# A change to a kernel

A Trainium2 kernel in raw Bass. Each change is traced through the code before it is run; then its result is given, and at the end why.

## The inputs

From the reference program:

~~~python
kernel_name = 'mk_seq_postln_d1_jaxref_r8_3b742f'
~~~

The reference program's inputs, by name, type and shape:

~~~text
L0_attn_x: float32 [2, 1024, 128]
L0_attn_W_q: float32 [128, 128]
L0_attn_W_k: float32 [128, 128]
L0_attn_W_v: float32 [128, 128]
L0_attn_W_o: float32 [128, 128]
L0_attn_gn_weight: float32 [128]
L0_attn_gn_bias: float32 [128]
L0_ffn_gate_w: float32 [8, 128]
L0_ffn_expert_bias: float32 [8]
L0_ffn_w1: float32 [8, 128, 352]
L0_ffn_w2: float32 [8, 352, 128]
L0_ffn_w3: float32 [8, 128, 352]
~~~

## The kernel

This version passes the check below.

~~~python
import numpy as np
import concourse.bass as bass
from concourse import mybir
from contextlib import ExitStack
B, T, D = 2, 1024, 128
H, DH = 16, 8
NE, TOPK, HID = 8, 2, 352
EPS = 1e-5
P = 128
C = 64
NG = 4
HG = H // NG
PAIRS = T // P
TILES = T * TOPK // P + NE - 1
SLOTS = TILES * P
NT = B * TILES
HC = (HID + P - 1) // P
HP = HC * P
_CONST = [("causal", NG * HG * C), ("ydecay", C), ("kdecay", 2 * D), ("sdecay", 2), ("headsel", HG), ("blockdiag", D),
          ("headmean", D), ("ident", P), ("before", P), ("ones", P), ("rank_e", NE * PAIRS), ("tilestart", NE * NE),
          ("tileid", TILES * NE), ("half", PAIRS)]
COL, _at = {}, 0
for _name, _n in _CONST:
    COL[_name] = (_at, _at + _n)
    _at += _n
NCONST = _at
def shape_constants():
    c = np.zeros((P, NCONST), np.float64)
    def put(name, a):
        c[:, COL[name][0]:COL[name][1]] = np.asarray(a, np.float64).reshape(a.shape[0], -1)
    gamma = 1.0 - 2.0 ** (-5.0 - np.arange(H))
    p = np.arange(P)
    s = p % C
    t = np.arange(C)
    g = gamma.reshape(1, NG, HG, 1)
    put("causal", np.where(t[None, None, None, :] >= s[:, None, None, None], g ** (-(s[:, None, None, None] + 1.0)), 0.0))
    head = p // DH
    put("ydecay", gamma[head][:, None] ** (t[None, :] + 1.0) / np.sqrt(DH))
    k0 = np.where(p[:, None] < C, gamma[head][None, :] ** (C - 1.0 - p[:, None]), 0.0)
    k1 = gamma[head][None, :] ** (2 * C - 1.0 - p[:, None])
    put("kdecay", np.stack([k0, k1], 1))
    put("sdecay", np.stack([gamma[head] ** C, gamma[head] ** (2 * C)], 1))
    put("headsel", (head % HG)[:, None] == np.arange(HG)[None, :])
    same = (head[:, None] == head[None, :]).astype(np.float64)
    put("blockdiag", same)
    put("headmean", same / DH)
    put("ident", np.eye(P))
    put("before", p[:, None] < p[None, :])
    put("ones", np.ones((P, P)))
    put("rank_e", np.broadcast_to(NE - np.arange(NE, dtype=float)[None, None, :], (P, PAIRS, NE)))
    put("tilestart", np.broadcast_to(P * np.arange(NE, dtype=float)[None, None, :], (P, NE, NE)))
    put("tileid", np.broadcast_to(np.arange(TILES, dtype=float)[None, :, None], (P, TILES, NE)))
    put("half", np.full((P, PAIRS), -0.5))
    return c.astype(np.float32)
def retention_moe_kernel(nc, x_tok, x_T, wqT, wkT, wvT, woT, gnw, gnb, gateT, ebias, w1, w2, w3, const, out):
    f32, i32 = mybir.dt.float32, mybir.dt.int32
    ALU = mybir.AluOpType
    ACT = mybir.ActivationFunctionType
    AX = mybir.AxisListType.X
    routed = [nc.dram_tensor(f"routed_rows{b}", [SLOTS, D], f32, kind="Internal").ap() for b in range(B)]
    answers = [nc.dram_tensor(f"expert_rows{b}", [SLOTS, D], f32, kind="Internal").ap() for b in range(B)]
    ctx = ExitStack()
    with ctx:
        def sb(name, shape, dt=f32):
            return ctx.enter_context(nc.sbuf_tensor(name, shape, dt))
        def sem(name):
            return ctx.enter_context(nc.semaphore(name))
        cst = sb("cst", [P, NCONST])
        def const_of(name, rows=P):
            return cst[0:rows, COL[name][0]:COL[name][1]]
        causal = const_of("causal").rearrange("p (g n) -> p g n", g=NG)
        ydecay, kdecay = const_of("ydecay"), const_of("kdecay").rearrange("p (j n) -> p j n", j=2)
        sdecay, headsel = const_of("sdecay"), const_of("headsel")
        blockdiag, headmean, ident = const_of("blockdiag"), const_of("headmean"), const_of("ident")
        wq_s, wk_s, wv_s, wo_s = (sb(n, [P, D]) for n in ("wq_s", "wk_s", "wv_s", "wo_s"))
        gate_s = sb("gate_s", [P, NE])
        gn_s = sb("gn_s", [P, 2])
        eb_s = sb("eb_s", [P, NE])
        w1_s, w3_s = sb("w1_s", [P, NE * HID]), sb("w3_s", [P, NE * HID])
        w2_s = sb("w2_s", [P, NE * HC * D])
        xres = sb("xres", [P, B * PAIRS, D])
        zeros = sb("zeros", [P, D])
        warm = sb("warm", [P, 512], mybir.dt.bfloat16)
        xT_all = sb("xT_all", [P, B * T])
        xt = sb("xt", [P, 2, P])
        qT, kT = sb("qT", [P, 2, P]), sb("kT", [P, 2, P])
        qx = sb("qx", [P, 2, HG, P])
        vx = sb("vx", [P, 2, H * 32])
        kd = sb("kd", [P, 2, 2, D])
        att = sb("att", [P, 2, NG, HG * C])
        um = sb("um", [P, 2, D])
        s0, s1 = sb("s0", [P, 2, D]), sb("s1", [P, 2, D])
        yT = sb("yT", [P, T])
        ystats = sb("ystats", [P, PAIRS, 6])
        gn = sb("gn", [P, 12])
        yn = sb("yn", [P, T])
        z = sb("z", [P, PAIRS, D])
        x1 = sb("x1", [P, B * PAIRS, D])
        x1T = sb("x1T", [P, PAIRS, P])
        lstats, lmv = sb("lstats", [P, PAIRS, 6]), sb("lmv", [P, PAIRS, 2])
        lvar, lrstd = sb("lvar", [P, PAIRS]), sb("lrstd", [P, PAIRS])
        rt = {n: sb("rt_" + n, [P, PAIRS, NE]) for n in ("d", "ex", "sc", "key", "eq", "oh1", "oh2", "w")}
        r8 = {n: sb("r8_" + n, [P, PAIRS]) for n in ("mx", "sum", "rc", "m", "f", "tot", "nt", "te", "ts", "off", "sl")}
        prob = sb("prob", [P, TOPK, PAIRS])
        ohe = sb("ohe", [P, NE, PAIRS])
        cum = sb("cum", [P, NE * PAIRS + 1])
        pos = sb("pos", [P, NE, PAIRS])
        gtt = sb("gtt", [P, NE, NE])
        tcmp, tsum = sb("tcmp", [1, TILES, NE]), sb("tsum", [1, TILES])
        slot = sb("slot", [P, B, TOPK, PAIRS], i32)
        expert = sb("expert", [1, NT], i32)
        xs = sb("xs", [P, B, TOPK, PAIRS, D])
        xg, xgT = sb("xg", [P, 2, D]), sb("xgT", [P, 2, P])
        act_s, hid = sb("act_s", [P, 2, HID]), sb("hid", [P, 2, HP])
        hT = sb("hT", [P, 2, HP])
        yo = sb("yo", [P, 2, D])
        bank = [ctx.enter_context(nc.psum_tensor(f"bank{i}", [P, 512], f32)) for i in range(8)]
        s_in = sem("s_in")
        warm_zero = sem("warm_zero")
        s_xres = sem("s_xres")
        s_moew = sem("s_moew")
        s_zero = sem("s_zero")
        s_blank = sem("s_blank")
        s_xT = sem("s_xT")
        xt_done = sem("xt_done")
        qkv_done = sem("qkv_done")
        proj_done = sem("proj_done")
        projev_done = sem("projev_done")
        kd_done = sem("kd_done")
        scores_done = sem("scores_done")
        att_done = sem("att_done")
        u_done = sem("u_done")
        um_done = sem("um_done")
        st_done = sem("st_done")
        y_done = sem("y_done")
        yev_done = sem("yev_done")
        yst_done = sem("yst_done")
        dch = sem("dch")
        gnst = sem("gnst")
        gnpe = sem("gnpe")
        var_ready = sem("var_ready")
        rstd_done = sem("rstd_done")
        gnab_done = sem("gnab_done")
        yn_done = sem("yn_done")
        o_done = sem("o_done")
        x1_done = sem("x1_done")
        x1t_pe = sem("x1t_pe")
        x1t_done = sem("x1t_done")
        logit_done = sem("logit_done")
        d_done = sem("d_done")
        exp_done = sem("exp_done")
        oh_done = sem("oh_done")
        rank_done = sem("rank_done")
        prob_done = sem("prob_done")
        slot_done = sem("slot_done")
        xs_done = sem("xs_done")
        scat_done = [sem(f"scat_done{b}") for b in range(B)]
        xg_loaded = [sem("xg_loaded0"), sem("xg_loaded1")]
        t1_done = sem("t1_done")
        xgT_done = sem("xgT_done")
        gate_done = sem("gate_done")
        up_done = sem("up_done")
        silu_done = sem("silu_done")
        hid_done = sem("hid_done")
        t2_done = sem("t2_done")
        hT_done = sem("hT_done")
        down_done = sem("down_done")
        yo_done = sem("yo_done")
        yo_stored = [sem("yo_stored0"), sem("yo_stored1")]
        gath_done = [sem(f"gath_done{b}") for b in range(B)]
        var2_ready = sem("var2_ready")
        rstd2_done = sem("rstd2_done")
        out_ready = sem("out_ready")
        stored = sem("stored")
        N_IN = 10 * 16
        HALF = PAIRS // 2
        block = ctx.enter_context(nc.Block())
        def bcast(ap, n):
            return ap.unsqueeze(2).broadcast_to([ap.shape[0], ap.shape[1], n])
        def vdiag(u):
            v = vx[:, u, :]
            step = v.ap[-1][0]
            return bass.AP(v.tensor, v.offset, [v.ap[0], [P * step, NG], [(32 + DH) * step, HG], [step, DH]])
        @block.sync
        def _(sp):
            for dst, src in ((wq_s, wqT), (wk_s, wkT), (wv_s, wvT)):
                sp.dma_start(dst[:, :], src).then_inc(s_in, 16)
            sp.dma_start(xt[:, :, :].rearrange("p n t -> p (n t)"), x_T[:, 0:2 * P]).then_inc(s_in, 16)
            sp.dma_start(cst[:, :], const).then_inc(s_in, 16)
            for dst, src in ((wo_s, woT), (gate_s, gateT), (eb_s, ebias)):
                sp.dma_start(dst[:, :], src).then_inc(s_in, 16)
            sp.dma_start(gn_s[:, 0:1], gnw).then_inc(s_in, 16)
            sp.dma_start(gn_s[:, 1:2], gnb).then_inc(s_in, 16)
            sp.dma_start(xT_all[:, :], x_T).then_inc(s_xT, 16)
            sp.dma_start(xres[:, :, :], x_tok.rearrange("(n p) d -> p n d", p=P)).then_inc(s_xres, 16)
            def load_tile(b, n, u, reuse=True):
                if reuse:
                    sp.wait_ge(t1_done, b * TILES + n - 1)
                sp.dma_start(xg[:, u, :], routed[b][bass.ds(n * P, P), :]).then_inc(xg_loaded[u], 16)
            def store_tile(b, n, u):
                sp.wait_ge(yo_done, b * TILES + n + 1)
                sp.dma_start(answers[b][bass.ds(n * P, P), :], yo[:, u, :]).then_inc(yo_stored[u], 16)
            LAG = TILES % 2 + 4
            for b in range(B):
                sp.wait_ge(scat_done[b], 16 * TOPK * PAIRS)
                u0 = b * TILES % 2
                for n in range(LAG):
                    load_tile(b, n, (u0 + n) % 2, b > 0 or n > 1)
                    if b:
                        store_tile(b - 1, TILES - LAG + n, (TILES - LAG + n) % 2)
                with sp.Fori(0, (TILES - LAG) // 2) as i:
                    for w in range(2):
                        load_tile(b, 2 * i + LAG + w, (u0 + LAG + w) % 2)
                        store_tile(b, 2 * i + w, (u0 + w) % 2)
            for n in range(TILES - LAG, TILES):
                store_tile(B - 1, n, (u0 + n) % 2)
            for b in range(B):
                for h in range(2):
                    sp.wait_ge(out_ready, 2 * b + h + 1)
                    t0 = b * PAIRS + h * HALF
                    sp.dma_start(out.rearrange("(n p) d -> p n d", p=P)[:, t0:t0 + HALF, :],
                                 z[:, h * HALF:(h + 1) * HALF, :]).then_inc(stored, 16)
            sp.wait_ge(stored, 16 * 2 * B)
        @block.gpsimd
        def _(pool):
            for n, a in enumerate((zeros[:, :], vx[:, :, :], hid[:, :, HID:HP], w2_s[HID - (HC - 1) * P:P, :], cum[:, 0:1])):
                pool.memset(a, 0.0).then_inc(s_zero, 1)
                pool.wait_ge(s_zero, n + 1)
            pool.wait_ge(s_in, N_IN)
            def rstd(dst, src):
                pool.tensor_tensor(out=dst, in0=src, in1=const_of("half")[:, 0:dst.shape[1]], op=ALU.pow)\
                    .then_inc(rstd_done, 1)
            def scatter(b):
                for k in range(TOPK):
                    for n in range(PAIRS):
                        pool.wait_ge(xs_done, TOPK * PAIRS * b + k * PAIRS + n + 1)
                        pool.indirect_dma_start(
                            out=routed[b][:, :], out_offset=bass.IndirectOffsetOnAxis(ap=slot[:, b, k, n:n + 1], axis=0),
                            in_=xs[:, b, k, n, :], in_offset=None).then_inc(scat_done[b], 16)
            def gather(b):
                for n in range(PAIRS):
                    for k in range(TOPK):
                        pool.indirect_dma_start(
                            out=xs[:, b, k, n, :], out_offset=None, in_=answers[b][:, :],
                            in_offset=bass.IndirectOffsetOnAxis(ap=slot[:, b, k, n:n + 1], axis=0))\
                            .then_inc(gath_done[b], 16)
            for b in range(B):
                pool.wait_ge(var_ready, 2 * b + 1)
                rstd(gn[:, 6:7], gn[:, 5:6])
                pool.wait_ge(var_ready, 2 * b + 2)
                rstd(lrstd[:, :], lvar[:, :])
                pool.wait_ge(slot_done, b + 1)
                if b == 0:
                    pool.wait_ge(s_blank, 16 * B)
                scatter(b)
            for b in range(B):
                last = (b + 1) * TILES
                pool.wait_ge(yo_stored[0], 16 * ((last + 1) // 2))
                pool.wait_ge(yo_stored[1], 16 * (last // 2))
                pool.wait_ge(scat_done[b], 16 * TOPK * PAIRS)
                gather(b)
            for b in range(B):
                pool.wait_ge(var_ready, 2 * B + b + 1)
                rstd(lrstd[:, :], lvar[:, :])
        @block.scalar
        def _(act):
            act.wait_ge(s_in, N_IN)
            def evacuate(p, u, reuse=True):
                act.wait_ge(qkv_done, p + 1)
                if reuse:
                    act.wait_ge(y_done, p - 1)
                nc.scalar.copy(qT[:, u, :], bank[0][:, 0:P])
                nc.scalar.copy(kT[:, u, :], bank[0][:, P:2 * P])
                nc.scalar.copy(vdiag(u), bank[0][:, 2 * P:3 * P].rearrange("p (g i d) -> p g i d", g=NG, i=HG))
                for i in range(HG):
                    last = nc.scalar.activation(qx[:, u, i, :], bank[0][:, 0:P], ACT.Copy, scale=headsel[:, i:i + 1])
                last.then_inc(projev_done, 1)
            def next_pair(p, u):
                act.wait_ge(proj_done, p + 1)
                nc.scalar.copy(xt[:, u, :], xT_all[:, bass.ds((p + 2) * P, P)]).then_inc(xt_done, 1)
            def load_expert_weights():
                for b in range(B):
                    act.dma_start(routed[b].rearrange("(n p) d -> p n d", p=P),
                                  zeros[:, :].unsqueeze(1).broadcast_to([P, TILES, D])).then_inc(s_blank, 16)
                act.dma_start(w1_s[:, :].rearrange("p (e n) -> p e n", e=NE), w1.rearrange("e p n -> p e n")).then_inc(s_moew, 16)
                act.dma_start(w3_s[:, :].rearrange("p (e n) -> p e n", e=NE), w3.rearrange("e p n -> p e n")).then_inc(s_moew, 16)
                w2v = w2_s[:, :].rearrange("p (e c n) -> p e c n", e=NE, c=HC)
                for c in range(HC):
                    rows = min(P, HID - c * P)
                    act.dma_start(w2v[0:rows, :, c, :], w2[:, c * P:c * P + rows, :].rearrange("e p n -> p e n"))\
                        .then_inc(s_moew, 16)
            act.wait_ge(s_zero, 5)
            for b in range(B):
                base = b * PAIRS
                for u in range(2):
                    evacuate(base + u, u, b > 0)
                    if b == 0 and u == 0:
                        act.wait_ge(s_xT, 16)
                    next_pair(base + u, u)
                if b == 0:
                    load_expert_weights()
                with act.Fori(0, PAIRS // 2 - 2) as i:
                    for u in range(2):
                        evacuate(base + 2 + 2 * i + u, u)
                        next_pair(base + 2 + 2 * i + u, u)
                for u in range(2):
                    evacuate(base + PAIRS - 2 + u, u)
                    if b + 1 < B:
                        next_pair(base + PAIRS - 2 + u, u)
                act.wait_ge(gnab_done, b + 1)
                if b > 0:
                    act.wait_ge(o_done, 2 * b)
                for h in range(2):
                    nc.scalar.activation(yn[:, h * 512:(h + 1) * 512], yT[:, h * 512:(h + 1) * 512], ACT.Identity,
                                         scale=gn[:, 7:8], bias=gn[:, 9:10]).then_inc(yn_done, 1)
                for h in range(2):
                    act.wait_ge(x1t_pe, 2 * b + h + 1)
                    if b > 0 and h == 0:
                        act.wait_ge(logit_done, b)
                    nc.scalar.copy(x1T[:, h * HALF:(h + 1) * HALF, :],
                                   bank[4 + h][:, :].rearrange("p (n d) -> p n d", n=HALF)).then_inc(x1t_done, 1)
                act.wait_ge(d_done, b + 1)
                nc.scalar.activation(rt["ex"][:, :, :], rt["d"][:, :, :], ACT.Exp).then_inc(exp_done, 1)
                act.wait_ge(prob_done, b + 1)
                for k in range(TOPK):
                    for n in range(PAIRS):
                        nc.scalar.activation(xs[:, b, k, n, :], x1[:, b * PAIRS + n, :], ACT.Copy,
                                             scale=prob[:, k, n:n + 1]).then_inc(xs_done, 1)
            def silu(g, u, reuse=True):
                act.wait_ge(gate_done, g + 1)
                if reuse:
                    act.wait_ge(hid_done, g - 1)
                nc.scalar.activation(act_s[:, u, :], bank[1 + u][:, 0:HID], ACT.Silu).then_inc(silu_done, 1)
            def hidden_T(g, u, reuse=True):
                act.wait_ge(t2_done, g + 1)
                if reuse:
                    act.wait_ge(down_done, g - 1)
                nc.scalar.copy(hT[:, u, :], bank[5][:, 0:HP]).then_inc(hT_done, 1)
            silu(0, 0, False)
            silu(1, 1, False)
            hidden_T(0, 0, False)
            silu(2, 0)
            hidden_T(1, 1, False)
            with act.Fori(0, (NT - 4) // 2) as i:
                for u in range(2):
                    g = 2 * i + 3 + u
                    silu(g, (3 + u) % 2)
                    hidden_T(g - 1, u % 2)
            silu(NT - 1, 1)
            hidden_T(NT - 2, 0)
            hidden_T(NT - 1, 1)
        @block.vector
        def _(dve):
            chain = [0]
            def link(ins):
                chain[0] += 1
                ins.then_inc(dch, 1)
                dve.wait_ge(dch, chain[0])
            V = nc.vector
            def decay_k(p, u):
                dve.wait_ge(proj_done, p + 1)
                V.tensor_tensor(out=kd[:, u, :, :], in0=bank[1][:, 0:D].unsqueeze(1).broadcast_to([P, 2, D]),
                                in1=kdecay, op=ALU.mult).then_inc(kd_done, 1)
            def decay_scores(p, u):
                for half in range(2):
                    dve.wait_ge(scores_done, 2 * p + half + 1)
                    for g in (2 * half, 2 * half + 1):
                        ins = V.tensor_tensor(out=att[:, u, g, :], in0=bank[2 + g][:, 0:HG * C],
                                              in1=causal[:, g, :], op=ALU.mult)
                    ins.then_inc(att_done, 1)
            def states(p, u):
                dve.wait_ge(u_done, p + 1)
                V.tensor_tensor(out=um[:, :, :], in0=bank[1][:, P:3 * P].rearrange("p (j n) -> p j n", j=2),
                                in1=blockdiag.unsqueeze(1).broadcast_to([P, 2, D]), op=ALU.mult).then_inc(um_done, 1)
                dve.wait_ge(um_done, p + 1)
                dve.wait_ge(y_done, p)
                V.scalar_tensor_tensor(out=s1[:, u, :], in0=s0[:, u, :], scalar=sdecay[:, 0:1], in1=um[:, 0, :],
                                       op0=ALU.mult, op1=ALU.add)
                V.scalar_tensor_tensor(out=s0[:, 1 - u, :], in0=s0[:, u, :], scalar=sdecay[:, 1:2], in1=um[:, 1, :],
                                       op0=ALU.mult, op1=ALU.add).then_inc(st_done, 1)
                dve.wait_ge(st_done, p + 1)
            def evacuate_y(p, local):
                dve.wait_ge(y_done, p + 1)
                for j in range(2):
                    ins = V.tensor_tensor(out=yT[:, bass.ds(local * P + j * C, C)], in0=bank[6 + j][:, 0:C], in1=ydecay,
                                          op=ALU.mult)
                ins.then_inc(yev_done, 1)
                dve.wait_ge(yev_done, p + 1)
                V.bn_stats(out=ystats[:, local, :] if isinstance(local, int) else
                           ystats[:, :, :].rearrange("p n s -> p (n s)")[:, bass.ds(local * 6, 6)],
                           in_=yT[:, bass.ds(local * P, P)]).then_inc(yst_done, 1)
            def layer_norm(dst, n_var, half_done):
                for n in range(PAIRS):
                    ins = V.bn_stats(out=lstats[:, n, :], in_=z[:, n, :])
                link(ins)
                for n in range(PAIRS):
                    ins = V.bn_aggr(out=lmv[:, n, :], in_=lstats[:, n, :])
                link(ins)
                V.tensor_scalar(lvar[:, :], lmv[:, :, 1], EPS, None, ALU.add).then_inc(var_ready, 1)
                dve.wait_ge(rstd_done, n_var)
                for h in range(2):
                    for n in range(h * HALF, (h + 1) * HALF):
                        ins = V.tensor_scalar(dst(n), z[:, n, :], lmv[:, n, 0:1], lrstd[:, n:n + 1],
                                              ALU.subtract, ALU.mult)
                    ins.then_inc(half_done, 1)
            V.memset(warm[:, :], 0.0).then_inc(warm_zero, 1)
            dve.wait_ge(s_in, N_IN)
            dve.wait_ge(s_zero, 5)
            for b in range(B):
                base = b * PAIRS
                link(V.memset(s0[:, 0, :], 0.0))
                decay_k(base, 0)
                decay_scores(base, 0)
                states(base, 0)
                decay_k(base + 1, 1)
                with dve.Fori(0, PAIRS // 2 - 1) as i:
                    for w in range(2):
                        p, u = 2 * i + 1 + w, (1 + w) % 2
                        decay_scores(base + p, u)
                        states(base + p, u)
                        evacuate_y(base + p - 1, p - 1)
                        decay_k(base + p + 1, 1 - u)
                decay_scores(base + PAIRS - 1, 1)
                states(base + PAIRS - 1, 1)
                evacuate_y(base + PAIRS - 2, PAIRS - 2)
                evacuate_y(base + PAIRS - 1, PAIRS - 1)
                dve.wait_ge(yst_done, base + PAIRS)
                V.bn_aggr(out=gn[:, 0:2], in_=ystats[:, :, :].rearrange("p n s -> p (n s)")).then_inc(gnst, 1)
                dve.wait_ge(gnpe, 2 * b + 1)
                link(V.tensor_copy(gn[:, 2:4], bank[1][:, 0:2]))
                link(V.tensor_tensor(out=gn[:, 11:12], in0=gn[:, 0:1], in1=gn[:, 2:3], op=ALU.subtract))
                V.tensor_tensor(out=gn[:, 4:5], in0=gn[:, 11:12], in1=gn[:, 11:12], op=ALU.mult).then_inc(gnst, 1)
                dve.wait_ge(gnpe, 2 * b + 2)
                V.scalar_tensor_tensor(out=gn[:, 5:6], in0=bank[1][:, 2:3], scalar=EPS, in1=gn[:, 3:4],
                                       op0=ALU.add, op1=ALU.add).then_inc(var_ready, 1)
                dve.wait_ge(rstd_done, 2 * b + 1)
                link(V.tensor_tensor(out=gn[:, 7:8], in0=gn[:, 6:7], in1=gn_s[:, 0:1], op=ALU.mult))
                link(V.tensor_tensor(out=gn[:, 8:9], in0=gn[:, 2:3], in1=gn[:, 7:8], op=ALU.mult))
                V.tensor_tensor(out=gn[:, 9:10], in0=gn_s[:, 1:2], in1=gn[:, 8:9], op=ALU.subtract).then_inc(gnab_done, 1)
                dve.wait_ge(s_xres, 16)
                for h in range(2):
                    dve.wait_ge(o_done, 2 * b + h + 1)
                    t0 = base + h * HALF
                    ins = V.tensor_tensor(out=z[:, h * HALF:(h + 1) * HALF, :],
                                          in0=bank[2 + h][:, :].rearrange("p (n d) -> p n d", n=HALF),
                                          in1=xres[:, t0:t0 + HALF, :], op=ALU.add)
                link(ins)
                layer_norm(lambda n: x1[:, base + n, :], 2 * b + 2, x1_done)
                t3 = {n: a[:, :, :] for n, a in rt.items()}
                logits = bank[0][:, 0:PAIRS * NE].rearrange("p (n e) -> p n e", e=NE)
                desc = const_of("rank_e").rearrange("p (n e) -> p n e", e=NE)
                dve.wait_ge(logit_done, b + 1)
                link(V.tensor_reduce(r8["mx"][:, :], logits, AX, ALU.max))
                V.tensor_tensor(out=t3["d"], in0=logits, in1=bcast(r8["mx"][:, :], NE), op=ALU.subtract).then_inc(d_done, 1)
                dve.wait_ge(exp_done, b + 1)
                link(V.tensor_reduce(r8["sum"][:, :], t3["ex"], AX, ALU.add))
                link(V.reciprocal(r8["rc"][:, :], r8["sum"][:, :]))
                link(V.tensor_tensor(out=t3["sc"], in0=t3["ex"], in1=bcast(r8["rc"][:, :], NE), op=ALU.mult))
                link(V.tensor_tensor(out=t3["key"], in0=t3["sc"],
                                     in1=eb_s[:, :].unsqueeze(1).broadcast_to([P, PAIRS, NE]), op=ALU.add))
                for k in range(TOPK):
                    oh = t3[f"oh{k + 1}"]
                    link(V.tensor_reduce(r8["m"][:, :], t3["key"], AX, ALU.max))
                    link(V.tensor_tensor(out=t3["eq"], in0=t3["key"], in1=bcast(r8["m"][:, :], NE), op=ALU.is_equal))
                    link(V.tensor_tensor(out=t3["w"], in0=t3["eq"], in1=desc, op=ALU.mult))
                    link(V.tensor_reduce(r8["f"][:, :], t3["w"], AX, ALU.max))
                    link(V.tensor_tensor(out=oh, in0=desc, in1=bcast(r8["f"][:, :], NE), op=ALU.is_equal))
                    if k == 0:
                        link(V.scalar_tensor_tensor(out=t3["key"], in0=oh, scalar=-3e38, in1=t3["key"],
                                                    op0=ALU.mult, op1=ALU.add))
                V.tensor_tensor(out=ohe[:, :, :].rearrange("p e n -> p n e"), in0=t3["oh1"], in1=t3["oh2"],
                                op=ALU.add).then_inc(oh_done, 1)
                for k in range(TOPK):
                    link(V.tensor_tensor(out=t3["w"], in0=t3["sc"], in1=t3[f"oh{k + 1}"], op=ALU.mult))
                    ins = V.tensor_reduce(prob[:, k, :], t3["w"], AX, ALU.add)
                    if k == 0:
                        link(ins)
                ins.then_inc(prob_done, 1)
                n64 = NE * PAIRS
                within, counts = bank[1][:, 0:n64], bank[1][:, n64:2 * n64]
                dve.wait_ge(rank_done, b + 1)
                link(V.tensor_tensor_scan(cum[:, 1:n64 + 1], const_of("ones")[:, 0:n64], counts, 0.0, ALU.mult, ALU.add))
                link(V.tensor_tensor(out=pos[:, :, :].rearrange("p e n -> p (e n)"), in0=cum[:, 1:n64 + 1], in1=counts,
                                     op=ALU.subtract))
                starts, ends = cum[:, 0:n64:PAIRS], cum[:, PAIRS:n64 + 1:PAIRS]
                link(V.tensor_tensor(out=r8["tot"][:, :], in0=ends, in1=starts, op=ALU.subtract))
                link(V.tensor_tensor(out=gtt[:, :, :], in0=bcast(r8["tot"][:, :], NE),
                                     in1=const_of("tilestart").rearrange("p (e j) -> p e j", j=NE), op=ALU.is_gt))
                link(V.tensor_reduce(r8["nt"][:, :], gtt[:, :, :], AX, ALU.add))
                link(V.tensor_tensor_scan(r8["te"][:, :], const_of("ones")[:, 0:NE], r8["nt"][:, :], 0.0, ALU.mult, ALU.add))
                link(V.tensor_tensor(out=r8["ts"][:, :], in0=r8["te"][:, :], in1=r8["nt"][:, :], op=ALU.subtract))
                link(V.scalar_tensor_tensor(out=r8["off"][:, :], in0=r8["ts"][:, :], scalar=float(P), in1=starts,
                                            op0=ALU.mult, op1=ALU.subtract))
                link(V.tensor_tensor(out=pos[:, :, :], in0=pos[:, :, :], in1=bcast(r8["off"][:, :], PAIRS), op=ALU.add))
                link(V.tensor_tensor(out=pos[:, :, :].rearrange("p e n -> p (e n)"),
                                     in0=pos[:, :, :].rearrange("p e n -> p (e n)"), in1=within, op=ALU.add))
                for k in range(TOPK):
                    link(V.tensor_tensor(out=t3["w"], in0=t3[f"oh{k + 1}"], in1=pos[:, :, :].rearrange("p e n -> p n e"),
                                         op=ALU.mult))
                    link(V.tensor_reduce(r8["sl"][:, :], t3["w"], AX, ALU.add))
                    link(V.tensor_copy(slot[:, b, k, :], r8["sl"][:, :]))
                link(V.tensor_tensor(out=tcmp[:, :, :], in0=const_of("tileid", 1).rearrange("p (g e) -> p g e", e=NE),
                                     in1=r8["te"][0:1, :].unsqueeze(1).broadcast_to([1, TILES, NE]), op=ALU.is_ge))
                link(V.tensor_reduce(tsum[:, :], tcmp[:, :, :], AX, ALU.add))
                V.tensor_scalar(expert[:, b * TILES:(b + 1) * TILES], tsum[:, :], float(NE - 1), None, ALU.min)\
                    .then_inc(slot_done, 1)
            def rows_T(g, u):
                dve.wait_ge(t1_done, g + 1)
                V.tensor_copy(xgT[:, u, :], bank[0][:, 0:P]).then_inc(xgT_done, 1)
            def hidden(g, u, reuse=True):
                dve.wait_ge(silu_done, g + 1)
                dve.wait_ge(up_done, g + 1)
                if reuse:
                    dve.wait_ge(t2_done, g - 1)
                V.tensor_tensor(out=hid[:, u, 0:HID], in0=bank[3 + u][:, 0:HID], in1=act_s[:, u, :], op=ALU.mult)\
                    .then_inc(hid_done, 1)
            def answer(g, u, slot_wait):
                dve.wait_ge(down_done, g + 1)
                if slot_wait is not None:
                    dve.wait_ge(yo_stored[u], slot_wait)
                V.tensor_copy(yo[:, u, :], bank[6][:, 0:D]).then_inc(yo_done, 1)
            rows_T(0, 0)
            rows_T(1, 1)
            hidden(0, 0, False)
            rows_T(2, 0)
            hidden(1, 1, False)
            for g in (2, 3):
                rows_T(g + 1, (g + 1) % 2)
                answer(g - 2, g % 2, None)
                hidden(g, g % 2)
            with dve.Fori(0, (NT - 6) // 2) as i:
                for u in range(2):
                    g = 2 * i + 4 + u
                    rows_T(g + 1, 1 - u)
                    answer(g - 2, u, 16 * (i + 1))
                    hidden(g, u)
            rows_T(NT - 1, 1)
            answer(NT - 4, 0, 16 * (NT // 2 - 2))
            hidden(NT - 2, 0)
            answer(NT - 3, 1, 16 * (NT // 2 - 2))
            hidden(NT - 1, 1)
            answer(NT - 2, 0, 16 * (NT // 2 - 1))
            answer(NT - 1, 1, 16 * (NT // 2 - 1))
            for b in range(B):
                dve.wait_ge(gath_done[b], 16 * TOPK * PAIRS)
                if b > 0:
                    dve.wait_ge(stored, 16 * 2 * b)
                link(V.tensor_tensor(out=z[:, :, :], in0=xs[:, b, 0, :, :], in1=xs[:, b, 1, :, :], op=ALU.add))
                link(V.tensor_tensor(out=z[:, :, :], in0=z[:, :, :], in1=x1[:, b * PAIRS:(b + 1) * PAIRS, :], op=ALU.add))
                layer_norm(lambda n: z[:, n, :], 2 * B + b + 1, out_ready)
        @block.tensor
        def _(pe):
            MM = nc.tensor.matmul
            def keep_warm(rounds):
                with pe.Fori(0, rounds):
                    for _ in range(4):
                        MM(bank[7][:, :], warm[:, 0:P], warm[:, :], start=True, stop=True)
            pe.wait_ge(warm_zero, 1)
            keep_warm(9)
            pe.wait_ge(s_in, N_IN)
            pe.wait_ge(s_zero, 5)
            def project(p, u, p_loaded=True):
                x = xt[:, u, :]
                if p_loaded:
                    pe.wait_ge(xt_done, p - 1)
                pe.wait_ge(projev_done, p)
                MM(bank[0][:, 0:P], wq_s[:, :], x, start=True, stop=True)
                MM(bank[0][:, P:2 * P], wk_s[:, :], x, start=True, stop=True)
                MM(bank[0][:, 2 * P:3 * P], x, wv_s[:, :], start=True, stop=True).then_inc(qkv_done, 1)
                pe.wait_ge(um_done, p)
                MM(bank[1][:, 0:D], x, wk_s[:, :], start=True, stop=True).then_inc(proj_done, 1)
            def scores(p, u):
                pe.wait_ge(projev_done, p + 1)
                for half in range(2):
                    for j, gg in ((0, 0), (1, 1), (1, 0), (0, 1)):
                        g = 2 * half + gg
                        r = slice(32 * g, 32 * g + 32)
                        c = slice(C * j, C * j + C)
                        last = MM(bank[2 + g][c, 0:HG * C], kT[r, u, c], qx[r, u, :, c], start=True, stop=True)
                    last.then_inc(scores_done, 1)
            def increments(p, u):
                pe.wait_ge(kd_done, p + 1)
                for j in range(2):
                    last = MM(bank[1][:, (1 + j) * P:(2 + j) * P], kd[:, u, j, :], vdiag(u), start=True, stop=True)
                last.then_inc(u_done, 1)
            def outputs(p, u):
                pe.wait_ge(att_done, 2 * p + 2)
                pe.wait_ge(st_done, p + 1)
                pe.wait_ge(yev_done, p)
                for j, s in enumerate((s0, s1)):
                    MM(bank[6 + j][:, 0:C], s[:, u, :], qT[:, u, C * j:C * j + C], start=True, stop=False,
                       skip_group_check=True)
                for i in range(HG):
                    for g in range(NG):
                        for j in range(2):
                            c = slice(C * j, C * j + C)
                            h = g * HG + i
                            last = MM(bank[6 + j][32 * g:32 * g + 32, 0:C],
                               vx[c, u, 32 * h:32 * h + 32],
                               att[c, u, g, i * C:(i + 1) * C], start=False, stop=i == HG - 1, skip_group_check=True)
                last.then_inc(y_done, 1)
            for b in range(B):
                base = b * PAIRS
                if b:
                    keep_warm(6)
                    pe.wait_ge(slot_done, b)
                project(base, 0, b > 0)
                scores(base, 0)
                increments(base, 0)
                project(base + 1, 1, b > 0)
                outputs(base, 0)
                with pe.Fori(0, PAIRS // 2 - 1) as i:
                    for w in range(2):
                        p, u = base + 2 * i + 1 + w, (1 + w) % 2
                        scores(p, u)
                        increments(p, u)
                        project(p + 1, 1 - u)
                        outputs(p, u)
                scores(base + PAIRS - 1, 1)
                increments(base + PAIRS - 1, 1)
                outputs(base + PAIRS - 1, 1)
                pe.wait_ge(um_done, base + PAIRS)
                pe.wait_ge(gnst, 2 * b + 1)
                MM(bank[1][:, 0:2], headmean, gn[:, 0:2], start=True, stop=True).then_inc(gnpe, 1)
                pe.wait_ge(gnst, 2 * b + 2)
                MM(bank[1][:, 2:3], headmean, gn[:, 4:5], start=True, stop=True).then_inc(gnpe, 1)
                for h in range(2):
                    pe.wait_ge(yn_done, 2 * b + h + 1)
                    for n in range(HALF):
                        t0 = (h * HALF + n) * P
                        last = MM(bank[2 + h][:, n * D:(n + 1) * D], yn[:, t0:t0 + P], wo_s[:, :], start=True, stop=True)
                    last.then_inc(o_done, 1)
                for h in range(2):
                    pe.wait_ge(x1_done, 2 * b + h + 1)
                    for n in range(HALF):
                        last = nc.tensor.transpose(bank[4 + h][:, n * P:(n + 1) * P], x1[:, base + h * HALF + n, :], ident)
                    last.then_inc(x1t_pe, 1)
                for h in range(2):
                    pe.wait_ge(x1t_done, 2 * b + h + 1)
                    for n in range(h * HALF, (h + 1) * HALF):
                        last = MM(bank[0][:, n * NE:(n + 1) * NE], x1T[:, n, :], gate_s[:, :], start=True, stop=True)
                last.then_inc(logit_done, 1)
                pe.wait_ge(oh_done, b + 1)
                n64 = NE * PAIRS
                o = ohe[:, :, :].rearrange("p e n -> p (e n)")
                MM(bank[1][:, 0:n64], const_of("before"), o, start=True, stop=True)
                MM(bank[1][:, n64:2 * n64], const_of("ones"), o, start=True, stop=True).then_inc(rank_done, 1)
            next_up = [pe.alloc_register(f"next_up{u}") for u in range(2)]
            next_down = [pe.alloc_register(f"next_down{u}") for u in range(2)]
            def load_expert(g, u):
                pe.reg_load(next_up[u], expert[0:1, bass.ds(g, 1)])
            def transpose_rows(g, u, n_loaded):
                pe.wait_ge(xg_loaded[u], n_loaded)
                pe.wait_ge(xgT_done, g)
                nc.tensor.transpose(bank[0][:, 0:P], xg[:, u, :], ident).then_inc(t1_done, 1)
            def gate_up(g, u, reuse=True):
                e = pe.snap(next_up[u])
                pe.wait_ge(xgT_done, g + 1)
                if reuse:
                    pe.wait_ge(hid_done, g - 1)
                MM(bank[1 + u][:, 0:HID], xgT[:, u, :], w1_s[:, bass.ds(e * HID, HID)], start=True, stop=True)\
                    .then_inc(gate_done, 1)
                MM(bank[3 + u][:, 0:HID], xgT[:, u, :], w3_s[:, bass.ds(e * HID, HID)], start=True, stop=True)\
                    .then_inc(up_done, 1)
            def transpose_hidden(g, u):
                pe.wait_ge(hid_done, g + 1)
                pe.wait_ge(hT_done, g)
                for c in range(HC):
                    last = nc.tensor.transpose(bank[5][:, c * P:(c + 1) * P], hid[:, u, c * P:(c + 1) * P], ident)
                last.then_inc(t2_done, 1)
            def down(g, u, reuse=True):
                e = pe.snap(next_down[u])
                pe.wait_ge(hT_done, g + 1)
                if reuse:
                    pe.wait_ge(yo_done, g)
                for c in range(HC):
                    last = MM(bank[6][:, 0:D], hT[:, u, c * P:(c + 1) * P], w2_s[:, bass.ds(e * (HC * D) + c * D, D)],
                              start=c == 0, stop=c == HC - 1)
                last.then_inc(down_done, 1)
            def advance(g, u, load=True):
                pe.reg_mov(next_down[u], next_up[u])
                if load:
                    load_expert(g + 2, u)
            pe.wait_ge(s_moew, 16 * (2 + HC))
            pe.wait_ge(slot_done, B)
            load_expert(0, 0)
            load_expert(1, 1)
            transpose_rows(0, 0, 16)
            transpose_rows(1, 1, 16)
            gate_up(0, 0, False)
            advance(0, 0)
            transpose_rows(2, 0, 32)
            gate_up(1, 1, False)
            advance(1, 1)
            transpose_hidden(0, 0)
            for g in (2, 3):
                transpose_rows(g + 1, 1 - g % 2, 16 * ((g + 1) // 2 + 1))
                gate_up(g, g % 2)
                down(g - 2, g % 2, g > 2)
                advance(g, g % 2)
                transpose_hidden(g - 1, 1 - g % 2)
            with pe.Fori(0, (NT - 6) // 2) as i:
                for u in range(2):
                    g = 2 * i + 4 + u
                    transpose_rows(g + 1, 1 - u, 16 * (i + 3 + u))
                    gate_up(g, u)
                    down(g - 2, u)
                    advance(g, u)
                    transpose_hidden(g - 1, 1 - u)
            transpose_rows(NT - 1, 1, 16 * (NT // 2))
            gate_up(NT - 2, 0)
            down(NT - 4, 0)
            advance(NT - 2, 0, False)
            transpose_hidden(NT - 3, 1)
            gate_up(NT - 1, 1)
            down(NT - 3, 1)
            advance(NT - 1, 1, False)
            transpose_hidden(NT - 2, 0)
            down(NT - 2, 0)
            transpose_hidden(NT - 1, 1)
            down(NT - 1, 1)
def kernel(L0_attn_x, L0_attn_W_q, L0_attn_W_k, L0_attn_W_v, L0_attn_W_o, L0_attn_gn_weight, L0_attn_gn_bias,
           L0_ffn_gate_w, L0_ffn_expert_bias, L0_ffn_w1, L0_ffn_w2, L0_ffn_w3):
    import concourse.bacc as bacc
    from concourse.bass_utils import run_bass_kernel_spmd
    def lay(a):
        return np.ascontiguousarray(a)
    x = np.asarray(L0_attn_x).reshape(B * T, D)
    arrays = {
        "x_tok": lay(x), "x_T": lay(x.T),
        "wqT": lay(np.asarray(L0_attn_W_q).T), "wkT": lay(np.asarray(L0_attn_W_k).T),
        "wvT": lay(np.asarray(L0_attn_W_v).T), "woT": lay(np.asarray(L0_attn_W_o).T),
        "gnw": lay(np.asarray(L0_attn_gn_weight).reshape(D, 1)), "gnb": lay(np.asarray(L0_attn_gn_bias).reshape(D, 1)),
        "gateT": lay(np.asarray(L0_ffn_gate_w).T),
        "ebias": lay(np.broadcast_to(np.asarray(L0_ffn_expert_bias)[None, :], (P, NE))),
        "w1": lay(L0_ffn_w1), "w2": lay(L0_ffn_w2), "w3": lay(L0_ffn_w3),
        "const": shape_constants(),
    }
    nc = bacc.Bacc("TRN2", target_bir_lowering=False, num_devices=1)
    args = [nc.dram_tensor(f"in_{n}", a.shape, mybir.dt.from_np(a.dtype), kind="ExternalInput").ap()
            for n, a in arrays.items()]
    args.append(nc.dram_tensor("out_0", (B * T, D), mybir.dt.float32, kind="ExternalOutput").ap())
    retention_moe_kernel(nc, *args)
    r = run_bass_kernel_spmd(nc, [{f"in_{n}": a for n, a in arrays.items()}], core_ids=[0])
    return r.results[0]["out_0"].reshape(B, T, D)
~~~

## The check

Each version is built for the chip and then run in the instruction-level simulator with its race detector on. The run must end, and the outputs must be finite and agree with the reference within bounds. A version can fail by a data race, a semaphore race, a deadlock, NaN or inf, wrong values, a read of memory that it has not written, or a refusal by the build. The simulator fills memory that was never written with NaN and refuses most reads of bytes that still belong to an earlier tile.

## Change 1, to the kernel above

~~~diff
--- before.py
+++ after.py
@@ -556,7 +556,7 @@
                     for _ in range(4):
                         MM(bank[7][:, :], warm[:, 0:P], warm[:, :], start=True, stop=True)
             pe.wait_ge(warm_zero, 1)
-            keep_warm(9)
+            keep_warm(13)
             pe.wait_ge(s_in, N_IN)
             pe.wait_ge(s_zero, 5)
             def project(p, u, p_loaded=True):
@@ -584,6 +584,8 @@
                     last = MM(bank[1][:, (1 + j) * P:(2 + j) * P], kd[:, u, j, :], vdiag(u), start=True, stop=True)
                 last.then_inc(u_done, 1)
             def outputs(p, u):
+                for _ in range(2):
+                    MM(bank[7][:, 256:512], warm[:, 0:P], warm[:, 0:256], start=True, stop=True)
                 pe.wait_ge(att_done, 2 * p + 2)
                 pe.wait_ge(st_done, p + 1)
                 pe.wait_ge(yev_done, p)
~~~

### Trace

1. Diff, in order.
   - Hunk 1: `keep_warm(9)` becomes `keep_warm(13)`. It touches `warm` (read) and `bank[7][:, :]` (write), with no semaphores.
   - Hunk 2: at the head of `outputs`, two matmuls write `bank[7][:, 256:512]` from `warm[:, 0:P]` and `warm[:, 0:256]`. They stand before the waits on `att_done`, `st_done` and `yev_done`, and increment nothing.

2. Hunk 1. The loop follows `pe.wait_ge(warm_zero, 1)`, which the DVE memset of `warm` increments. No other engine touches bank 7 until `evacuate_y`, which needs `y_done` >= 1, and that comes much later from PE. Four more rounds only add time.

3. Operand legality of hunk 2. `warm` is [128, 512] bf16, and both operands are bf16 from partition 0. The output is 128 x 256 fp32, 1024 bytes, inside one 2 KiB bank. `warm` is written once and never overwritten. Both operands are legal and initialised.

4. Do the new `start=True` matmuls damage an accumulation? The Trainium skill's PSUM page says that such a matmul clears the written bits of the whole bank over the quadrants written. In `outputs(p)` the y group in `bank[7][:, 0:C]` opens after them with its own `start=True`. The group of pair p-1 ended earlier in PE program order, and matmuls complete in order. No group is open, and clearing bits leaves data in columns 0:64 intact. The sums stay right.

5. Who else uses bank 7? `evacuate_y` reads `bank[6 + j][:, 0:C]`, so j = 1 is bank 7, all 128 partitions, on DVE. The line that keeps PE off that bank until the read ends is `pe.wait_ge(yev_done, p)` in `outputs`. The new matmuls precede it. Does some earlier PE wait imply it?

6. First trip, b = 0. `outputs(0, 0)` has no earlier y read, so its new matmuls are alone. In the loop, i = 0, w = 0, p = 1: PE runs `scores(1)`, `increments(1)`, `project(2)`, `outputs(1)`. Waits passed before the new matmuls are `projev_done` >= 2, `kd_done` >= 2, `xt_done` >= 1, and `um_done` >= 2 in `project(2)`.
   DVE's order is `decay_scores(1)`, `states(1)`, `evacuate_y(0)`, `decay_k(2)`. The increment of `um_done` to 2 sits inside `states(1)`, ahead of the s1/s0 updates and ahead of `evacuate_y(0)`. `kd_done` = 2 was given by `decay_k(1)`, earlier still.
   ACT does not help: `evacuate(2)` waits `y_done` >= 1, which PE itself raised, and says nothing of DVE's read.

7. So after `um_done` = 2, PE issues one projection matmul into bank 1 and then the two bank 7 writes, while DVE runs two small `scalar_tensor_tensor` ops and then reads banks 6 and 7 for pair 0. No semaphore path joins the bank 7 read to the new writes in either direction. The next one that would, `yev_done` >= 1, is waited on after them.

8. Middle trip, p = 4: `project(5)` waits `um_done` >= 5, given in `states(4)`, and `evacuate_y(3)` follows it on DVE. Same gap. Last, p = 7: `increments(7)` waits `kd_done` >= 8, given by `decay_k(7)`, which follows `evacuate_y(5)` but precedes `evacuate_y(6)`. The read for pair 6 stays unordered with `outputs(7)`.

9. Do disjoint columns (0:64 against 256:512) excuse it? The same PSUM page states that a TensorE write and a VectorE read on one bank and quadrant at once raise `PSUM_COLLISION` even at disjoint columns, and that guarding must be by bank and quadrant, not by address. Both accesses span all four quadrants. The kernel follows that rule elsewhere: `pe.wait_ge(um_done, p)` holds the write of `bank[1][:, 0:D]` until the read of columns 128:384 is done. The conflict stands.

10. Deadlock or values otherwise? The added matmuls carry no waits or increments, so every count is unchanged. In batch 1, `outputs(8)` writes bank 7 after PE has waited through `gnst` and `slot_done` >= 1, which follow the last evacuation of batch 0, so that place is ordered.

11. Weighing. Values, counts and space are sound. The fault met first is the PE write of `bank[7][:, 256:512]` in `outputs(1, 1)`, unordered with DVE's read of `bank[7][:, 0:64]` in `evacuate_y(0, 0)`. The gap recurs for each later pair except the first of batch 1. The forecast is a bank conflict reported as a data race. The remaining doubt is whether the detector judges by bank rather than by bytes.

Verdict before the run: it fails with a data race (chance of passing: 11 in 100).

### Result

The version failed with a data race.

~~~text
PsumBankConflict: PSUM bank conflict (core 0): DVE READ(bank7) and the earlier PE WRITE(bank7) both use PSUM bank 7, partitions 0-31, and nothing orders them: the earlier instruction is PE instruction #122 and engine DVE is only synchronized with PE instructions through #116.
Prior Instruction I-1613 :  PE Matmult out=[dt.float32@bank7_set+256:[[512, 128], [1, 256]]] in=[dt.bfloat16@warm_set:[[512, 128], [1, 256]], dt.bfloat16@warm_set:[[512, 128], [1, 128]]] start_tensor_calc=True stop_tensor_calc=True tile_size=(128, 128) tile_position=(0, 0) 
Current Instruction I-844 : DVE TensorTensor out=[dt.float32@yT_set:R[DVE_tmp_849][[1024, 128], [1, 64]]] in=[dt.float32@bank7_set:[[512, 128], [1, 64]], dt.float32@cst_set+1024:[[2310, 128], [1, 64]]] op=AluOpType.mult  update:S[yev_done]++1
~~~

## Trying a fix

Steps 5 to 7 found this fault. PE #122 (I-1613) is the new write at `bank7_set+256`; I-844 is `evacuate_y`'s read, and DVE is synchronized with PE only through #116. The repair puts `pe.wait_ge(yev_done, p)` before both new matmuls.

~~~diff
--- before.py
+++ after.py
@@ -585,9 +585,9 @@
                 last.then_inc(u_done, 1)
             def outputs(p, u):
+                pe.wait_ge(yev_done, p)
                 for _ in range(2):
                     MM(bank[7][:, 256:512], warm[:, 0:P], warm[:, 0:256], start=True, stop=True)
                 pe.wait_ge(att_done, 2 * p + 2)
                 pe.wait_ge(st_done, p + 1)
-                pe.wait_ge(yev_done, p)
                 for j, s in enumerate((s0, s1)):
                     MM(bank[6 + j][:, 0:C], s[:, u, :], qT[:, u, C * j:C * j + C], start=True, stop=False,
~~~

The wait for `yev_done` >= p covers the bank 7 read of pair p-1, and the read of pair p follows `y_done`, raised after the new matmuls. The three waits only change order, and none of their increments depends on the new matmuls, so no deadlock should arise. The y group still opens after both matmuls, so its written bits are safe. The small remaining risk is a second conflict hidden by the first. Chance of passing: 95 in 100.

The patched version passed the check.

The run confirms that no reported conflict remains in the simulator; the patched version was not run on a chip. The patch cures the fault and adds no needless order. It gives up an overlap: DVE runs `evacuate_y(p - 1)` after `states(p)`, so except for each batch's first pair, `att_done` and `st_done` are already met when the new matmuls start. Neither `keep_warm(13)` nor the matmuls were tested alone.

## Why change 1 failed

The Trainium skill's PSUM page gives the deciding rule: a TensorE write and a VectorE read conflict when they use one bank and quadrant at once, even at disjoint columns. Before the change, all bank 7 writes in `outputs` stood behind `pe.wait_ge(yev_done, p)`. A chip could be harmed when the accesses overlap: `PSUM_COLLISION` and wrong data for the reader (not run).

The trace in hindsight. Steps 6 and 7 decided it, and both hold. Step 11's doubt, whether the detector judges by bank or by bytes, is settled: it reported columns 256:512 against 0:64. The gaps for later pairs in step 8 follow from the code, but no run shows them, as the first conflict ended the failing run.

To carry over. When filler matmuls are added to a PSUM bank that another engine accesses, check that they are ordered against that engine's earlier and later accesses to the quadrants they write in that bank, even if their columns are unused.
